# Ordering of the last batch's accumulating row writes: expert-level gating through the Vector engine and a new semaphore

A Trainium2 kernel in raw Bass, reviewed for correctness before it was run.

## The reference

~~~python
import numpy as np
import jax
import jax.numpy as jnp
def _softmax(x, axis=-1):
    return jax.nn.softmax(x, axis=axis)
def _gelu(x):
    return jax.nn.gelu(x, approximate=True)
def _silu(x):
    return jax.nn.silu(x)
def _sigmoid(x):
    return jax.nn.sigmoid(x)
def _layernorm(x, axis=-1, eps=1e-05):
    m = jnp.mean(x, axis=axis, keepdims=True)
    v = jnp.var(x, axis=axis, keepdims=True)
    return (x - m) / jnp.sqrt(v + eps)
def _scatter_add(tgt, idx, src, axis=0):
    return tgt.at[idx].add(src)
def _segment_sum(src, seg, n):
    return jax.ops.segment_sum(src, seg, n)
kernel_name = 'mk_seq_preln_d1_jaxref_r4_335a24'
def setup_inputs(seed: int=0):
    np.random.seed(seed)
    _w = jnp.asarray
    def _L0_attn_setup():
        import jax, jax.numpy as jnp
        from jax import lax
        import numpy as np
        D_MODEL, D_STATE, D_CONV, EXPAND = (256, 16, 4, 2)
        D_INNER = EXPAND * D_MODEL
        DT_RANK = D_MODEL // 16
        B_SZ, L_SEQ = (2, 512)
        def _selective_scan(u, dt, A, Bm, Cm, Dvec):
            def step(h, inputs):
                u_t, dt_t, B_t, C_t = inputs
                dA = jnp.exp(dt_t[:, :, None] * A[None])
                dBu = (dt_t * u_t)[:, :, None] * B_t[:, None, :]
                h = dA * h + dBu
                y = jnp.einsum('bdn,bn->bd', h, C_t)
                return (h, y)
            xs = (u.transpose(1, 0, 2), dt.transpose(1, 0, 2), Bm.transpose(1, 0, 2), Cm.transpose(1, 0, 2))
            h0 = jnp.zeros((u.shape[0], u.shape[2], A.shape[1]), u.dtype)
            _, ys = lax.scan(step, h0, xs)
            return ys.transpose(1, 0, 2) + u * Dvec
        key = jax.random.key(seed)
        ks = jax.random.split(key, 8)
        x = jax.random.normal(ks[0], (B_SZ, L_SEQ, D_MODEL), jnp.float32)
        inp = {'x': x, 'ln_g': jnp.ones((D_MODEL,), jnp.float32), 'ln_b': jnp.zeros((D_MODEL,), jnp.float32), 'W_in': jax.random.normal(ks[1], (2 * D_INNER, D_MODEL), jnp.float32) / np.sqrt(D_MODEL), 'conv_w': jax.random.normal(ks[2], (D_INNER, D_CONV), jnp.float32) / np.sqrt(D_CONV), 'conv_b': jnp.zeros((D_INNER,), jnp.float32), 'W_xp': jax.random.normal(ks[3], (DT_RANK + 2 * D_STATE, D_INNER), jnp.float32) / np.sqrt(D_INNER), 'W_dt': jax.random.normal(ks[4], (D_INNER, DT_RANK), jnp.float32) / np.sqrt(DT_RANK), 'b_dt': jax.random.normal(ks[5], (D_INNER,), jnp.float32) * 0.1 - 4.0, 'A_log': jnp.broadcast_to(jnp.log(jnp.arange(1, D_STATE + 1, dtype=jnp.float32)), (D_INNER, D_STATE)).copy(), 'D': jnp.ones((D_INNER,), jnp.float32), 'W_out': jax.random.normal(ks[6], (D_MODEL, D_INNER), jnp.float32) / np.sqrt(D_INNER)}
        return inp
    _L0_attn_in = _L0_attn_setup()
    def _L0_ffn_setup():
        import jax, jax.numpy as jnp
        import numpy as np
        EMBED = 256
        NUM_EXPERTS = 8
        TOP_K = 2
        key = jax.random.key(seed)
        ks = jax.random.split(key, 6)
        scale = EMBED ** (-0.5)
        return {'x': jax.random.normal(ks[0], (4, 1024, EMBED), jnp.float32), 'router_w': jax.random.normal(ks[1], (EMBED, NUM_EXPERTS), jnp.float32) * scale, 'router_b': jnp.zeros((NUM_EXPERTS,), jnp.float32), 'we_gate': jax.random.normal(ks[2], (NUM_EXPERTS, EMBED, EMBED), jnp.float32) * scale, 'we_up': jax.random.normal(ks[3], (NUM_EXPERTS, EMBED, EMBED), jnp.float32) * scale, 'we_down': jax.random.normal(ks[4], (NUM_EXPERTS, EMBED, EMBED), jnp.float32) * scale}
    _L0_ffn_in = _L0_ffn_setup()
    _d = {'L0_attn_x': _L0_attn_in['x'], 'L0_attn_ln_g': _L0_attn_in['ln_g'], 'L0_attn_ln_b': _L0_attn_in['ln_b'], 'L0_attn_W_in': _L0_attn_in['W_in'], 'L0_attn_conv_w': _L0_attn_in['conv_w'], 'L0_attn_conv_b': _L0_attn_in['conv_b'], 'L0_attn_W_xp': _L0_attn_in['W_xp'], 'L0_attn_W_dt': _L0_attn_in['W_dt'], 'L0_attn_b_dt': _L0_attn_in['b_dt'], 'L0_attn_A_log': _L0_attn_in['A_log'], 'L0_attn_D': _L0_attn_in['D'], 'L0_attn_W_out': _L0_attn_in['W_out'], 'L0_ffn_router_w': _L0_ffn_in['router_w'], 'L0_ffn_router_b': _L0_ffn_in['router_b'], 'L0_ffn_we_gate': _L0_ffn_in['we_gate'], 'L0_ffn_we_up': _L0_ffn_in['we_up'], 'L0_ffn_we_down': _L0_ffn_in['we_down']}
    _x0 = _d['L0_attn_x']
    _d['L0_attn_x'] = jax.random.normal(jax.random.fold_in(jax.random.key(seed), 1), (8, 1024, 256), dtype=_x0.dtype)
    del _x0
    return _d
def reference(L0_attn_x, L0_attn_ln_g, L0_attn_ln_b, L0_attn_W_in, L0_attn_conv_w, L0_attn_conv_b, L0_attn_W_xp, L0_attn_W_dt, L0_attn_b_dt, L0_attn_A_log, L0_attn_D, L0_attn_W_out, L0_ffn_router_w, L0_ffn_router_b, L0_ffn_we_gate, L0_ffn_we_up, L0_ffn_we_down):
    def _L0_attn_ref(x, ln_g, ln_b, W_in, conv_w, conv_b, W_xp, W_dt, b_dt, A_log, D, W_out):
        import jax, jax.numpy as jnp
        from jax import lax
        import numpy as np
        D_MODEL, D_STATE, D_CONV, EXPAND = (256, 16, 4, 2)
        D_INNER = EXPAND * D_MODEL
        DT_RANK = D_MODEL // 16
        B_SZ, L_SEQ = (2, 512)
        def _selective_scan(u, dt, A, Bm, Cm, Dvec):
            def step(h, inputs):
                u_t, dt_t, B_t, C_t = inputs
                dA = jnp.exp(dt_t[:, :, None] * A[None])
                dBu = (dt_t * u_t)[:, :, None] * B_t[:, None, :]
                h = dA * h + dBu
                y = jnp.einsum('bdn,bn->bd', h, C_t)
                return (h, y)
            xs = (u.transpose(1, 0, 2), dt.transpose(1, 0, 2), Bm.transpose(1, 0, 2), Cm.transpose(1, 0, 2))
            h0 = jnp.zeros((u.shape[0], u.shape[2], A.shape[1]), u.dtype)
            _, ys = lax.scan(step, h0, xs)
            return ys.transpose(1, 0, 2) + u * Dvec
        d_inner, d_conv = conv_w.shape
        dt_rank = W_dt.shape[1]
        d_state = A_log.shape[1]
        mu = jnp.mean(x, axis=-1, keepdims=True)
        var = jnp.mean(jnp.square(x - mu), axis=-1, keepdims=True)
        xn = (x - mu) * lax.rsqrt(var + 1e-05) * ln_g + ln_b
        xz = jnp.einsum('bld,ed->ble', xn, W_in)
        u, z = jnp.split(xz, 2, axis=-1)
        u_c = lax.conv_general_dilated(u.transpose(0, 2, 1), conv_w[:, None, :], window_strides=(1,), padding=[(d_conv - 1, 0)], feature_group_count=d_inner)
        u_c = jax.nn.silu((u_c + conv_b[None, :, None]).transpose(0, 2, 1))
        x_dbl = jnp.einsum('bld,ed->ble', u_c, W_xp)
        dt, Bm, Cm = jnp.split(x_dbl, [dt_rank, dt_rank + d_state], axis=-1)
        dt = jax.nn.softplus(jnp.einsum('blr,dr->bld', dt, W_dt) + b_dt)
        A = -jnp.exp(A_log)
        y = _selective_scan(u_c, dt, A, Bm, Cm, D)
        y = y * jax.nn.silu(z)
        out = jnp.einsum('ble,de->bld', y, W_out)
        return x + out
    def _L0_ffn_ref(x, router_w, router_b, we_gate, we_up, we_down):
        import jax, jax.numpy as jnp
        import numpy as np
        EMBED = 256
        NUM_EXPERTS = 8
        TOP_K = 2
        x_shape = x.shape
        x_flat = x.reshape(-1, x_shape[-1])
        num_tokens = x_flat.shape[0]
        router_logits = x_flat @ router_w + router_b
        topk_weights, topk_indices = jax.lax.top_k(router_logits, k=TOP_K)
        topk_weights = jax.nn.softmax(topk_weights, axis=-1)
        token_idx_mesh = jnp.repeat(jnp.arange(num_tokens), TOP_K)
        expert_idx_mesh = topk_indices.reshape(-1)
        sort_permutation = jnp.argsort(expert_idx_mesh)
        sorted_expert_idx = expert_idx_mesh[sort_permutation]
        sorted_token_idx = token_idx_mesh[sort_permutation]
        group_sizes = jnp.bincount(sorted_expert_idx, length=NUM_EXPERTS)
        sorted_tokens = x_flat[sorted_token_idx]
        ff_gate = jax.lax.ragged_dot(sorted_tokens, we_gate, group_sizes)
        ff_up = jax.lax.ragged_dot(sorted_tokens, we_up, group_sizes)
        activated = jax.nn.silu(ff_gate) * ff_up
        ff_out = jax.lax.ragged_dot(activated, we_down, group_sizes)
        sorted_weights = topk_weights.reshape(-1)[sort_permutation]
        ff_out = ff_out * sorted_weights[:, None]
        output_flat = jnp.zeros_like(x_flat).at[sorted_token_idx].add(ff_out)
        return output_flat.reshape(x_shape)
    x = L0_attn_x
    x = x + _L0_attn_ref(_layernorm(x, axis=-1), L0_attn_ln_g, L0_attn_ln_b, L0_attn_W_in, L0_attn_conv_w, L0_attn_conv_b, L0_attn_W_xp, L0_attn_W_dt, L0_attn_b_dt, L0_attn_A_log, L0_attn_D, L0_attn_W_out)
    x = x + _L0_ffn_ref(_layernorm(x, axis=-1), L0_ffn_router_w, L0_ffn_router_b, L0_ffn_we_gate, L0_ffn_we_up, L0_ffn_we_down)
    return x
_drawn_inputs = setup_inputs
def setup_inputs(seed=0):
    import zlib
    import numpy as np
    out = dict(_drawn_inputs(seed))
    spreads = {'L0_attn_ln_g': (1.0, 0.2),
     'L0_attn_ln_b': (0.0, 0.1),
     'L0_attn_conv_b': (0.0, 0.1),
     'L0_attn_D': (1.0, 0.6),
     'L0_ffn_router_b': (0.0, 0.8)}
    factors = {'L0_attn_b_dt': 64.0,
     'L0_attn_W_xp': 8.0,
     'L0_attn_W_dt': 8.0,
     'L0_attn_A_log': 2.717,
     'L0_ffn_router_w': 8.0,
     'L0_ffn_we_gate': 8.0,
     'L0_ffn_we_up': 8.0,
     'L0_ffn_we_down': 8.0}
    for name, (base, spread) in spreads.items():
        noise = np.random.default_rng([zlib.crc32(name.encode()), seed]).standard_normal(out[name].shape)
        drawn = base * np.exp(spread * noise) if base else spread * noise
        out[name] = jnp.asarray(drawn.astype(out[name].dtype))
    for name, factor in factors.items():
        out[name] = (out[name] * factor).astype(out[name].dtype)
    return out
~~~

## The kernel before

This version passed the check below.

Parts that the change does not touch are left out, as marked.

~~~python
from contextlib import ExitStack
import numpy as np
import concourse.bass as bass
from concourse import mybir
F32 = mybir.dt.float32
U32 = mybir.dt.uint32
ALU = mybir.AluOpType
ACT = mybir.ActivationFunctionType
AX_X = mybir.AxisListType.X
P = 128
BATCH, SEQ, DM = 8, 1024, 256
DI, NS, TAPS, RANK = 512, 16, 4, 16
NE = 8
T = 512
NQ = BATCH * SEQ // T
QT = T // P
DC = DM // P
CC = DI // P
R = 4
G = NS // R
J = P // 32
UN = CC * G
EPS = 1e-5
CAP = NQ * T + P
ZERO_PAGE = NE * CAP
ROWS = ZERO_PAGE + P
RW = DM + 2
NOWHERE = 4.0 * NQ * T
LAST = 3 * NE - 2
NTH = 16
FIRST = -UN - 7
SCATTER = 8
LG, PL, WT = 2, 13, 3
NX, NY = 7, 2
LATE_FROM = UN * NQ + 1
TILE_AT = [17, 20, 22, 24, 26, 28, 29, 31]
TAIL_AT = 9
class Batch:
    def __init__(self, q, before):
        self.q, self.b = q, q % 3
        self.ready = UN * (q + 1)
        self.nk = LAST if q == NQ - 1 else 2 * QT if q > 0 else 1
        self.tiles = before.tiles + before.nk if before else 0
        rows = [(k, t) for k in range(2) for t in range(QT)]
        a_slot = 2 if q >= NQ - 2 else 2
# ... lines 46 to 54 left out
ALL = []
for q in range(NQ):
    ALL.append(Batch(q, ALL[-1] if ALL else None))
TILES = 2 * QT * NQ + NE - 1
assert ALL[-1].tiles + ALL[-1].nk == TILES
NT, NK = QT * NQ, LAST
BEGINS = {}
for g in ALL:
    for k in range(g.nk):
        assert g.at[k] not in BEGINS and g.at[k] > max(BEGINS, default=-99)
        BEGINS[g.at[k]] = g, k
TOTAL_SLOTS = ALL[-1].at[-1] + 9
OWN = ALL[-1].tiles
NEW_ROWS = 15
def scattered(s):
    return [(g.q, k, t) for g in ALL for (k, t), at in g.scatter.items() if at == s]
def tiles_in(s, late=None):
    return [BEGINS[s]] if s in BEGINS and late in (None, s >= LATE_FROM) else []
MAKES = {(-21, 2): ["X0"], (-20, 1): ["X1"], (-20, 3): ["U0"], (-19, 4): ["U1"], (-17, 1): ["W0"], (-17, 2): ["W1"],
         (-14, 0): ["U2"], (-14, 1): ["U3"], (-12, 0): ["W2"], (-12, 4): ["W3"], (-11, 2): ["P0"], (-10, 3):
# ... lines 75 to 77 left out
TAKES = {(-20, 0): ["X0"], (-20, 2): ["X1"], (-19, 2): ["U0"], (-18, 0): ["U1"], (-17, 1): ["W0"], (-16, 1): ["W1"],
# ... lines 79 to 103 left out
TURNED, DOWN = [], []
for s in range(FIRST, TOTAL_SLOTS):
    for _ in tiles_in(s - 3, False):
        DOWN.append((s, len(TURNED)))
    for _ in tiles_in(s, False):
        TURNED.append((s, len(DOWN)))
RESULTS_BEFORE = [sum(d[0] < s for d in DOWN) for s, _ in TURNED]
TOKENS_BEFORE = [n for _, n in DOWN]
TOKENS_WITH = [sum(t[0] <= s for t in TURNED) for s, _ in DOWN]
LATE = len(TURNED)
RING = [item for s in range(FIRST, TOTAL_SLOTS) for place in range(5) for item in made_in(s, place)]
MADE = {item: k + 1 for k, item in enumerate(RING)}
TAKEN = {item: k + 1 for k, item in enumerate(RING)}
FIVE = sum(q == 0 and name[0] in "XUWPZ" or name == "D0" and q == 0 for q, name in RING)
assert all(q == 0 for q, _ in RING[:FIVE])
BANK = {item: k % 5 if k < FIVE else 0 for k, item in enumerate(RING)}
BEFORE = {}
for k, item in enumerate(RING):
    BEFORE[item] = next((o for o in reversed(RING[max(0, k - 5):k]) if BANK[o] == BANK[item]), None)
MADE_ALL, TAKEN_ALL = {}, {}
# ... lines 124 to 126 left out
def mamba_moe(nc, x, w_in, w_xp, w_dt, w_out, w_moe, chan, a_log, ln_gb, r_w, r_b, consts, out):
    with ExitStack() as ctx:
        def sb(name, shape, dt=F32):
            return ctx.enter_context(nc.sbuf_tensor(name, shape, dt))
        def ps(name, shape):
            return ctx.enter_context(nc.psum_tensor(name, shape, F32))
        def sem(name):
            return ctx.enter_context(nc.semaphore(name))
# ... lines 135 to 149 left out
        REPS = 9222
# ... lines 151 to 168 left out
        AT = 2 * P + 32 + 2 * NE
# ... lines 170 to 217 left out
        te_pad = sb("te_pad", [P, NE], U32)
        turn = sb("turn", [P, LAST], U32)
        xt = sb("xt", [P, NX, RW])
        xT = sb("xT", [P, 2, DC, P])
        yt = sb("yt", [P, NY, DM])
        FREE = 6 * DM * NE
        xt_own = lies(FREE, NEW_ROWS, RW)
        past2 = lies(FREE + NEW_ROWS * RW, LAST, NE + 2)
        turnf = lies(FREE + NEW_ROWS * RW + LAST * (NE + 2), LAST)
        yt_own = lies(REPS + 4 * J * T, LAST, DM)
        assert FREE + NEW_ROWS * RW + LAST * (NE + 3) <= REPS + 4 * J * T and LAST * DM <= 3 * J * T
        th = sb("th", [P, 2, DC, P])
        hT = sb("hT", [P, 2, DC, P])
# ... lines 231 to 237 left out
        bc_d = nc.dram_tensor("bc_d", (2 * NS, T), F32, kind="Internal").ap()
        dt_d = nc.dram_tensor("dt_d", (2, 2, CC, P, T), F32, kind="Internal").ap()
        sorted_x = nc.dram_tensor("sorted_x", (ROWS, RW), F32, kind="Internal").ap()
# ... lines 241 to 279 left out
        s_h3 = sem("s_h3")
        s_carry3 = sem("s_carry3")
        s_hp = sem("s_hp")
        s_ymm = sem("s_ymm")
        s_yg = sem("s_yg")
        s_x2w = sem("s_x2w")
        s_xf = sem("s_xf")
        s_lg = sem("s_lg")
        s_gap = sem("s_gap")
        s_ge = sem("s_ge")
        s_w12 = sem("s_w12")
        s_hot = sem("s_hot")
        s_place = sem("s_place")
        s_pos = sem("s_pos")
        s_past = sem("s_past")
        s_te = sem("s_te")
        s_sct = [[sem(f"s_sct{k}{i}") for i in range(2)] for k in range(2)]
        s_swap = sem("s_swap")
        s_xt = [sem(f"s_xt{i}") for i in range(NX)]
        s_wall = sem("s_wall")
        s_turn = sem("s_turn")
        s_th = sem("s_th")
        s_last = sem("s_last")
        s_wgu = [sem(f"s_wgu{i}") for i in range(2)]
        s_wdn = [sem(f"s_wdn{i}") for i in range(2)]
        s_ta = sem("s_ta")
        s_tg = sem("s_tg")
        s_td = sem("s_td")
        s_xv = sem("s_xv")
        s_yv = sem("s_yv")
        s_tanh = sem("s_tanh")
        s_ga = sem("s_ga")
        s_h = sem("s_h")
        s_add = sem("s_add")
        s_order = sem("s_order")
        s_token = sem("s_token")
        s_none = sem("s_none")
        s_state = sem("s_state")
        s_pad = sem("s_pad")
        s_tables = sem("s_tables")
        s_zero = sem("s_zero")
        x_v = x.rearrange("b (h i p) d -> (b h) p i d", h=SEQ // T, p=P)
        out_v = out.rearrange("b (h i p) d -> (b h) p i d", h=SEQ // T, p=P)
        out_rows = out.rearrange("b s d -> (b s) d")
        def wait(eng, s, value):
            if value > 0:
                eng.wait_ge(s, value)
        def rows_of(v):
            k = v - OWN
            return xt[:, v % NX, :] if k < 0 else xt_own[:, k, :] if k < NEW_ROWS else xt[:, k - NEW_ROWS, :]
        def result_of(v):
            return yt[:, v % NY, :] if v < OWN else yt_own[:, v - OWN, :]
        def by_parity(v):
            return 16 * (v // 2 + 1)
        def late_pg(v):
            return p_g[:, :, :].rearrange("p f t -> p (f t)") if v % 2 == 0 else yps[:, :]
        def gate(g, v):
            return late_pg(v)[:, 0:DM].rearrange("p (c t) -> p c t", t=P) if v >= LATE else p_g[:, 0:DC, :]
        def up(g, v):
            return late_pg(v)[:, DM:2 * DM].rearrange("p (c t) -> p c t", t=P) if v >= LATE else p_g[:, DC:2 * DC, :]
        def scattered_all(eng, k, q):
            eng.wait_ge(s_sct[k][q % 2], 16 * QT * (q // 2 + 1))
        def bank(q, name):
            k = BANK[q, name]
            return dA[:, k - 1, :] if k > 0 else ring[:, :]
        block = ctx.enter_context(nc.Block())
        @block.sync
        def _(sp):
            sp.dma_start(xs[:, 0], x_v[0]).then_inc(s_x[0], 16)
            skip = 2 * P + 32
            for dst, src in ((const_s[:, 0:skip], consts[:, 0:skip]), (const_s[:, skip:], consts[:, skip + P:]), (ln_s[:], ln_gb),
# ... lines 351 to 399 left out
            def tile_row(eng, g, k):
                return eng.value_load(tb[0:1, g.b, k:k + 1], min_val=0, max_val=ZERO_PAGE)
            def load_tile(g, k):
                v = g.tiles + k
                if k == 0:
                    scattered_all(sp, 0, g.q)
                    scattered_all(sp, 1, g.q)
                    sp.wait_ge(s_te, g.q + 1)
                    if g.q == NQ - 1:
                        sp.wait_ge(s_zero, 16 * (NE + 1))
                if v < OWN:
                    wait(sp, s_add, 16 * (v - NX + 1))
                elif k == 0:
                    sp.wait_ge(s_dbu, UN * NQ)
                    sp.wait_ge(s_exp, J * UN * NQ)
                elif k == NEW_ROWS:
                    sp.wait_ge(s_add, 16 * OWN)
                if v >= OWN:
                    sp.wait_ge(s_xt[v % NX], 16 * (v // NX))
                at = tile_row(sp, g, k)
                sp.dma_start(rows_of(v), sorted_x[bass.ds(at, P), :]).then_inc(s_xt[v % NX], 16)
            chosen = {}
            def load_expert(g, k):
                v = g.tiles + k
                sp.wait_ge(s_te, g.q + 1)
                e = chosen[v] = sp.value_load(te[0:1, g.b, k:k + 1], min_val=0, max_val=NE - 1)
                wait(sp, s_tg, v - 1)
                sp.dma_start(w_e[:, v % 2, 0:DC * 2 * DM],
                             w_moe[bass.ds(e, 1), :, 0:DC * 2 * DM].rearrange("a p n -> p (a n)")).then_inc(s_wgu[v % 2], 16)
            def load_down(g, k):
                v = g.tiles + k
                e = chosen.pop(v)
                wait(sp, s_td, v - 1)
                sp.dma_start(w_e[:, v % 2, DC * 2 * DM:DC * 3 * DM],
                             w_moe[bass.ds(e, 1), :, DC * 2 * DM:DC * 3 * DM].rearrange("a p n -> p (a n)")).then_inc(s_wdn[v % 2], 16)
            def no_tokens(e):
                sp.wait_ge(s_none, 2)
                if e < NE:
                    sp.wait_ge(s_pad, 1)
                    at = sp.value_load(te_pad[0:1, e:e + 1], min_val=0, max_val=ZERO_PAGE - T - P)
                    dst, n = sorted_x[bass.ds(at, T + P), :].rearrange("(k p) d -> p k d", p=P), (T + P) // P
                else:
# ... lines 442 to 457 left out
            for s in range(FIRST, TOTAL_SLOTS):
                q, n = s // UN, s % UN
                front = 0 <= q + 1 < NQ
                for p, k in pieces(s, (-4, -1, 1, 6), (-10, -1, 3, 6)):
                    store_dt(p, k)
                if q >= 0 and front and n == 7 or s == -13:
                    store_bc(q + 1)
                if n == 4 and 0 <= q - 1 < NQ:
                    store_x2(q - 1)
                if n == 4 and 2 <= q + 2 < NQ:
                    load_x(q + 2)
                for g, k in tiles_in(s - 1, False):
                    load_down(g, k)
                for g, k in tiles_in(s + 1):
                    load_tile(g, k)
                if q >= 0 and front and n >= 12:
                    load_b(q + 1, n - 12)
                if s == -12:
                    for g in range(G):
                        load_b(0, g)
                if q == NQ - 1 and n in (4, 5, 6, 7, 9, 10, 13, 14):
                    load_late((4, 5, 6, 7, 9, 10, 13, 14).index(n))
                if 0 <= q < NQ and n in (0, 4, 8):
                    load_rep(q, n // G + 1, (0, 1))
                if q >= 0 and front and n == 12 or s == -9:
                    load_rep(q + 1, 0, (0, 1))
                if 0 <= q < NQ and n - 1 in (0, 4, 8):
                    load_rep(q, (n - 1) // G + 1, (2, 3))
                if q >= 0 and front and n - 1 == 12 or s == -9:
                    load_rep(q + 1, 0, (2, 3))
                if n == 0 and 0 <= q < NQ:
                    load_c(q, G - 1)
                if front and n >= 13:
                    load_c(q + 1, n - 13)
                for g, k in tiles_in(s + 1, False):
                    load_expert(g, k)
                if q == NQ - 1:
                    for e, at in enumerate((11, 11, 12, 12, 13, 13, 14, 14, 15)):
                        if n == at:
                            no_tokens(e)
            sp.wait_ge(s_add, 16 * TILES)
            sp.wait_ge(s_x2w, 16 * NQ)
        @block.tensor
        def _(pe):
# ... lines 502 to 528 left out
            def dt_proj(q, c):
                pe.wait_ge(s_ract, TAKEN[q, "P0"])
                pe.matmul(bank(q, f"D{c}"), w_dt_s[:, c * P:(c + 1) * P], xd[:], start=True, stop=True).then_inc(s_ring, 1)
            def out_proj(q, a):
                pe.wait_ge(s_yg, CC * (q + 1))
                pe.wait_ge(s_xs, q + 1)
                for i in range(2 * a, 2 * a + 2):
                    for c in range(CC):
                        pe.matmul(ring[:, i % 2 * DM:i % 2 * DM + DM], sz[:, q % 2, c, i * P:(i + 1) * P],
                                  w_out_s[:, c, :], start=c == 0, stop=False)
                    last = pe.matmul(ring[:, i % 2 * DM:i % 2 * DM + DM], ident, xs[:, q % 3, i, :], start=False, stop=True)
                last.then_inc(s_ring, 1)
            def transpose_xf(q, c):
# ... lines 542 to 545 left out
            def router(q):
                pe.wait_ge(s_ract, TAKEN_ALL[q, "F"])
                pe.matmul(ring[:, 0:QT * NE].rearrange("p (i e) -> p i e", e=NE), const_s[0:1, 2 * P + 32 + NE:2 * P + 33 + NE].to_broadcast([1, P]),
                          rb_s[0:1, :].unsqueeze(1).to_broadcast([1, QT, NE]), start=True, stop=False, skip_group_check=True)
                for i in range(QT):
                    for c in range(DC):
                        last = pe.matmul(ring[:, i * NE:(i + 1) * NE], xfT[:, c, i * P:(i + 1) * P], rw_s[:, c, :],
                                         start=False, stop=c == DC - 1, skip_group_check=True)
                last.then_inc(s_ring, 1)
            def ranks(q):
# ... lines 556 to 559 left out
                rows = ring[:, 0:(n + 2) * NE].rearrange("p (i e) -> p i e", e=NE)
                pe.matmul(rows[:, 0:n + 1], ident, r5[:, n:n + 1, :].to_broadcast([P, n + 1, NE]), start=True, stop=False, skip_group_check=True)
                pe.matmul(rows[:, n + 1:n + 2], ident, r5[:, n + 1:n + 2, :], start=False, stop=False, skip_group_check=True)
                for k in range(2):
                    pe.matmul(rows[:, 0:n], before, hot[:, k, 0:n, :], start=False, stop=False, skip_group_check=True)
                    for i in range(n):
                        later = n + 1 - i
                        last = pe.matmul(rows[:, i + 1:n + 2], ones, hot[:, k, i:i + 1, :].to_broadcast([P, later, NE]),
                                         start=False, stop=k == 1 and i == n - 1, skip_group_check=True)
                last.then_inc(s_ring, 1)
            def make(item):
# ... lines 571 to 594 left out
            def weigh(u):
# ... lines 596 to 599 left out
                if g == 0:
                    wait(pe, s_yg, CC * q + c)
                    pe.matmul(yps[:], d_skip[:, c, :], uc[:, q % 2, c, :], start=True, stop=False, skip_group_check=True)
                pe.wait_ge(s_m2, u + 1)
                pe.wait_ge(s_hp, u + 1)
                for j in range(J):
                    last = pe.matmul(yps[32 * j:32 * j + 32, :], sumsel, hs[:, u % 3, j, :],
                                     start=False, stop=g == G - 1, skip_group_check=True)
                last.then_inc(s_ymm, 1)
            def down(g, k):
                v = g.tiles + k
                pe.wait_ge(s_h, v + 1)
                pe.wait_ge(s_wdn[v % 2], by_parity(v))
# ... lines 613 to 618 left out
            def tile_transpose(g, k):
                v = g.tiles + k
                pe.wait_ge(s_xt[v % NX], 16 * (v // NX + 1))
                wait(pe, s_xv, v)
# ... lines 623 to 626 left out
            def gate_up(g, k):
                v = g.tiles + k
                pe.wait_ge(s_xv, v + 1)
                pe.wait_ge(s_wgu[v % 2], by_parity(v))
# ... lines 631 to 636 left out
            def late_transpose(g, k):
                v = g.tiles + k
                pe.wait_ge(s_xt[v % NX], 16 * (v // NX + 1))
                if v == LATE:
# ... lines 641 to 647 left out
            def late_gate_up(g, k):
                v = g.tiles + k
                pe.wait_ge(s_te, g.q + 1)
                e = expert[v] = pe.value_load(te[0:1, g.b, k:k + 1], min_val=0, max_val=NE - 1)
                pe.wait_ge(s_xv, v + 1)
                if v == LATE:
# ... lines 654 to 660 left out
            def late_turn(g, k):
                v = g.tiles + k
                pe.wait_ge(s_h, v + 1)
                wait(pe, s_th, v - LATE - 1)
# ... lines 665 to 667 left out
            def late_down(g, k):
                v = g.tiles + k
                pe.wait_ge(s_th, v - LATE + 1)
                wait(pe, s_yv, v)
                e = expert.pop(v)
                for c in range(DC):
                    last = pe.matmul(p_a[:, DM:2 * DM], hT2[:, v % 2, c, :], arena[:, bass.ds(e * (6 * DM) + (4 + c) * DM, DM)],
                                     start=c == 0, stop=c == DC - 1)
                last.then_inc(s_td, 1)
            for s in range(FIRST, TOTAL_SLOTS):
                for g, k in tiles_in(s - 3, False):
                    down(g, k)
                for g, k in tiles_in(s - 4, True):
                    late_down(g, k)
                for g, k in tiles_in(s - 3, True):
                    late_turn(g, k)
                for item in made_in(s, 0):
                    make(item)
                if 0 < s <= UN * NQ:
                    weigh(s - 1)
                for g, k in tiles_in(s - 1, False):
                    gate_up(g, k)
                for g, k in tiles_in(s - 1, True):
                    late_gate_up(g, k)
                for item in made_in(s, 1):
                    make(item)
                for g, k in tiles_in(s, False):
                    tile_transpose(g, k)
                for g, k in tiles_in(s, True):
                    late_transpose(g, k)
                for item in made_in(s, 2):
                    make(item)
                for item in made_in(s, 3):
                    make(item)
                for item in made_in(s, 4):
                    make(item)
            pe.wait_ge(s_order, 3)
            pe.wait_ge(s_add, pe.value_load(turn[0:1, 5:6], min_val=16 * OWN, max_val=16 * TILES))
        @block.scalar
        def _(act):
            act.wait_ge(s_w, 80)
            act.wait_ge(s_init, 9)
            def decay_rates():
                act.wait_ge(s_w2, 96)
                act.activation(a_s[:], a_s[:], ACT.Exp).then_inc(s_a, 1)
                act.wait_ge(s_a, 1)
                act.activation(a_s[:], a_s[:], ACT.Copy, scale=-1.0).then_inc(s_a, 1)
                act.wait_ge(s_a, 2)
            def diagonals(c):
                for k in range(TAPS):
                    act.activation(d_conv[:, c, k, :], ident, ACT.Copy, scale=chan_s[:, c, k:k + 1]).then_inc(s_diag, 1)
                act.activation(d_skip[:, c, :], ident, ACT.Copy, scale=chan_s[:, c, TAPS + 2:TAPS + 3]).then_inc(s_diag, 1)
            def totals(q):
                act.wait_ge(s_x[q % 3], 16 * (q // 3 + 1))
                wait(act, s_rs[0], q)
                free(0, q)
                for i in range(QT):
                    last = act.activation(xn[:, i, :], xs[:, q % 3, i, :], ACT.Copy, scale=-1.0 / DM, accum_out=rst[:, 0, i, 11:12])
                last.then_inc(s_tot, 1)
            def free(k, q):
                if k == 0:
                    if q > 0:
                        act.wait_ge(s_ring, MADE_ALL[q - 1, "X"])
                    if q >= 3:
                        act.wait_ge(s_ring, MADE[q - 3, "R0"])
                elif q >= 2:
                    act.wait_ge(s_ring, MADE_ALL[q - 2, "F"])
                    scattered_all(act, 0, q - 2)
                    scattered_all(act, 1, q - 2)
            def squares(k, q):
                if k == 0:
                    act.wait_ge(s_tot, q + 1)
                else:
# ... lines 741 to 849 left out
            def decay(u, j):
# ... lines 851 to 855 left out
                wait(act, s_m01 if j < 2 else s_m2 if j == 2 else s_h3, u)
                if u > 0 and (u - 1) // UN % 2 == 0 and j != 3:
                    act.wait_ge(s_carry01 if j < 2 else s_carry2, UN * ((u - 1) // UN // 2) + (u - 1) % UN + 1)
                act.activation(dA[:, j, :], rep_dt[:, c % 2, j, :], ACT.Exp, scale=a_s[:, n, j:j + 1]).then_inc(s_exp, 1)
# ... lines 860 to 880 left out
            def take_xt(g, k):
                v = g.tiles + k
                act.wait_ge(s_ta, v + 1)
                wait(act, s_tg, v - 1)
                src = dA[:, 2 + v % 2, 0:DM] if v >= LATE else p_a[:, 0:DM]
                act.activation(xT[:, v % 2], src.rearrange("p (c t) -> p c t", t=P), ACT.Copy).then_inc(s_xv, 1)
            def take_y(g, k):
                v = g.tiles + k
                act.wait_ge(s_td, v + 1)
                if v < LATE:
                    wait(act, s_ta, TOKENS_WITH[v])
                if v < OWN:
                    wait(act, s_add, 16 * (v - NY + 1))
                elif k == 0:
                    act.wait_ge(s_ymm, UN * NQ)
                act.activation(result_of(v), p_a[:, DM:2 * DM], ACT.Copy, scale=rows_of(v)[:, DM:DM + 1]).then_inc(s_yv, 1)
            def late_take(g, k):
                v = g.tiles + k
                act.wait_ge(s_turn, v - LATE + 1)
                wait(act, s_td, v - 1)
                act.activation(hT2[:, v % 2], dA[:, v % 2, 0:DM].rearrange("p (c t) -> p c t", t=P), ACT.Copy).then_inc(s_th, 1)
            def tanh(g, k):
                v = g.tiles + k
                act.wait_ge(s_tg, v + 1)
                wait(act, s_h, v - 1)
                act.activation(th[:, v % 2], gate(g, v), ACT.Tanh, scale=0.5).then_inc(s_tanh, 1)
            diagonals(0)
            for s in range(FIRST, TOTAL_SLOTS):
# ... lines 909 to 913 left out
                for p in range(NQ):
                    if s == ALL[p].swap + 1:
                        second_weight(p)
                for g, k in tiles_in(s - 3, True):
                    late_take(g, k)
                for p in ahead(s, 9, -19):
                    totals(p)
                if 0 <= s < UN * NQ and q % 2 == 0:
                    keep01(s)
                if n == 3 and 0 <= q - 1 < NQ:
                    squares(1, q - 1)
                for g, k in tiles_in(s - 4, True):
                    take_y(g, k)
                if 0 <= s + 1 < UN * NQ:
# ... lines 928 to 939 left out
                if 0 <= s + 1 < UN * NQ:
                    decay(s + 1, 3)
                for g, k in tiles_in(s - 3, False):
                    take_y(g, k)
                for item in taken_in(s, 3):
                    take(item)
                if 0 <= s < UN * NQ and q % 2 == 0:
                    keep2(s)
                for item in taken_in(s, 4):
                    take(item)
                for g, k in tiles_in(s):
                    take_xt(g, k)
                if 0 <= s + 1 < UN * NQ:
                    decay(s + 1, 2)
                if 0 <= s < UN * NQ and q % 2 == 0:
                    keep3(s)
                for g, k in tiles_in(s - 1):
                    tanh(g, k)
                if n == 3 and 0 <= q - 1 < NQ:
                    norm_x2(q - 1)
                if s in (FIRST + 3, FIRST + 4, FIRST + 5):
# ... lines 961 to 964 left out
        def _(dve):
# ... lines 966 to 1036 left out
            def place(q):
# ... lines 1038 to 1060 left out
                dve.wait_ge(s_place, c)
                e = step_of(dve.tensor_tensor_scan(upto[:], ones_e.to_broadcast([P, NE + 1]), count_e[:], 0.0, ALU.mult, ALU.add))
                dve.wait_ge(s_place, e)
                f = step_of(dve.tensor_tensor(past[:, 0:nk, 0:NE + 1], upto[:].unsqueeze(1).to_broadcast([P, nk, NE + 1]),
                                              iota_k[:, 0:nk].unsqueeze(2).to_broadcast([P, nk, NE + 1]), ALU.is_le))
                g5 = step_of(dve.scalar_tensor_tensor(base[:, 1:NE + 1], upto[:, 0:NE], -float(P), head[:], ALU.mult, ALU.add))
                h = step_of(dve.tensor_scalar(some[:], upto[:], float(nk), None, ALU.min))
                dve.wait_ge(s_place, g5)
                i = step_of(dve.tensor_tensor(step[:, 0:NE + 1], base[:, 1:NE + 2], base[:, 0:NE + 1], ALU.subtract))
                dve.wait_ge(s_place, f)
                dve.tensor_reduce(tef[:, 0:nk], past[:, 0:nk, 1:NE], AX_X, ALU.add).then_inc(s_past, 1)
                dve.wait_ge(s_place, h)
                j = step_of(dve.tensor_tensor(taken[:], some[:, 1:NE + 1], some[:, 0:NE], ALU.subtract))
                dve.wait_ge(s_place, i)
                dve.wait_ge(s_past, q + 1)
                starts = past2 if last else past
                if last:
                    dve.wait_ge(s_dbu, UN * NQ)
                    dve.wait_ge(s_exp, J * UN * NQ)
                k = step_of(dve.tensor_tensor(starts[:, 0:nk], past[:, 0:nk], step[:].unsqueeze(1).to_broadcast([P, nk, NE + 2]), ALU.mult))
                dve.wait_ge(s_place, j)
                dve.scalar_tensor_tensor(r5[:, QT + 1, :], taken[:], -float(P), r5[:, QT + 1, :], ALU.mult, ALU.add).then_inc(s_state, 1)
                dve.tensor_copy(te[:, g.b, 0:nk], tef[:, 0:nk])
                dve.wait_ge(s_place, k)
                m = step_of(dve.tensor_reduce(tbf[:, 0:nk], starts[:, 0:nk], AX_X, ALU.add))
                dve.wait_ge(s_place, m)
                dve.tensor_scalar(tb[:, g.b, 0:nk], tbf[:, 0:nk], float(ZERO_PAGE), None, ALU.min).then_inc(s_te, 1)
                assert done[0] == PL * (q + 1)
                if last:
                    dve.tensor_tensor(past[:, :, 1:NE + 1], past[:, :, 1:NE + 1],
                                      count_e[:, 1:NE + 1].unsqueeze(1).to_broadcast([P, LAST, NE]), ALU.mult).then_inc(s_order, 1)
                    dve.wait_ge(s_order, 1)
                    dve.tensor_reduce(turnf, past[:, :, 1:NE + 1], AX_X, ALU.add).then_inc(s_order, 1)
                    dve.wait_ge(s_order, 2)
                    dve.tensor_scalar(turn[:], turnf, 16.0, 16.0 * OWN, ALU.mult, ALU.add).then_inc(s_order, 1)
            def activate(g, k):
                v = g.tiles + k
                dve.wait_ge(s_tanh, v + 1)
                dve.scalar_tensor_tensor(th[:, v % 2], th[:, v % 2], 1.0, gate(g, v), ALU.add, ALU.mult).then_inc(s_ga, 1)
                dve.wait_ge(s_ga, v + 1)
                if v < LATE + 2:
                    wait(dve, s_td, v - 1)
                else:
                    dve.wait_ge(s_turn, v - LATE - 1)
                dve.tensor_tensor(hT[:, v % 2], th[:, v % 2], up(g, v), ALU.mult).then_inc(s_h, 1)
            for s in range(FIRST, TOTAL_SLOTS):
                q, n = s // UN, s % UN
                unit = 0 <= s < UN * NQ
                tail = 0 <= q - 1 < NQ
                if unit:
                    unit_first(s)
                if unit:
                    unit_third(s)
                for p in range(NQ):
                    if s == UN * (p + 1) + 8:
                        weights(p)
                        place(p)
                if unit:
                    unit_second(s)
                for g, k in tiles_in(s - 2):
                    activate(g, k)
                if unit:
                    unit_last(s)
                if unit and n in (4, 8, 12):
                    gated(q, n // G - 1)
                if tail and n == 0:
                    gated(q - 1, CC - 1)
                if n == 6 and tail:
                    route(q - 1)
                if s == FIRST + 4:
                    tables()
        @block.gpsimd
        def _(pool):
            pool.memset(base[:, 0:1], 0.0).then_inc(s_init, 1)
            pool.memset(base[:, NE + 1:NE + 2], float(ZERO_PAGE)).then_inc(s_init, 1)
            pool.memset(step[:, NE + 1:NE + 2], 1.0).then_inc(s_init, 1)
            pool.memset(count_e[:, 0:1], 0.0).then_inc(s_init, 1)
            pool.memset(xd[:], 0.0).then_inc(s_init, 1)
            pool.memset(nhalf[:], -0.5).then_inc(s_init, 1)
            pool.memset(one[:], 1.0).then_inc(s_init, 1)
            pool.memset(mshare[:], -1.0 / DM).then_inc(s_init, 1)
            pool.memset(zero3[:], 0.0).then_inc(s_init, 1)
            pool.wait_ge(s_init, 9)
            def deviation(q):
                count = [3 * q]
                def then(ins):
                    ins.then_inc(s_pow[0], 1)
                    count[0] += 1
                    pool.wait_ge(s_pow[0], count[0])
                def cols(i):
                    return rst[:, 0, :, i:i + 2]
                pool.wait_ge(s_sq[0], q + 1)
                wait(pool, s_xs, q)
                pool.tensor_scalar(rst[:, 0, :, 0], square[:, 0], 1.0 / DM, EPS, ALU.mult, ALU.add)
                then(pool.tensor_scalar(rst[:, 0, :, 1], square[:, 0], (1.0 + EPS) / DM, EPS * EPS, ALU.mult, ALU.add))
                then(pool.tensor_tensor(cols(4), cols(0), nhalf[:, 0:2].unsqueeze(1).to_broadcast([P, QT, 2]), ALU.pow))
                then(pool.tensor_tensor(cols(6), cols(4), rst[:, 0, :, 11:12].to_broadcast([P, QT, 2]), ALU.mult))
# ... lines 1158 to 1182 left out
                end = T - 1 if q % 2 == 0 else T
                pool.tensor_tensor(hs[:, u % 3, 3, 0:end], hs[:, u % 3, 3, 0:end], c_bc[:, g, 0:end], ALU.mult).then_inc(s_hp, 1)
            def round_off(q, c):
                pool.wait_ge(s_s, CC * q + c + 1)
                pool.tensor_tensor(t_s[:], t_s[:], dtub[:, c % 2, :], ALU.add).then_inc(s_t, 1)
            def less_lost(q, c):
                v = CC * q + c
                pool.wait_ge(s_l, v + 1)
                pool.wait_ge(s_t, v + 1)
                pool.tensor_tensor(dtub[:, c % 2, :], dtub[:, c % 2, :], t_s[:], ALU.add).then_inc(s_sub, 1)
            def plus_relu(q, c):
                v = CC * q + c
                pool.wait_ge(s_sub, v + 1)
                pool.tensor_tensor(dtb[:, c % 2, :], dtb[:, c % 2, :], dtub[:, c % 2, :], ALU.add).then_inc(s_sp, 1)
            def dtu(q, c):
                pool.wait_ge(s_sp, CC * q + c + 1)
                pool.wait_ge(s_uc, q + 1)
                pool.tensor_tensor(dtub[:, c % 2, :], dtb[:, c % 2, :], uc[:, q % 2, c, :], ALU.mult).then_inc(s_dt, 1)
            def scatter(q, k, t):
                pool.wait_ge(s_pos, q + 1)
                pool.wait_ge(s_w12, WT * (q + 1))
                pool.wait_ge(s_token, q + 1)
                if k == 1:
                    pool.wait_ge(s_swap, q + 1)
                if q == NQ - 1:
                    pool.wait_ge(s_zero, 16 * (NE + 1))
                pool.indirect_dma_start(out=sorted_x, out_offset=bass.IndirectOffsetOnAxis(ap=pos[:, q % 2, k, t:t + 1], axis=0),
                                        in_=xf[:, q % 2, t, :], in_offset=None).then_inc(s_sct[k][q % 2], 16)
            def add_rows(g, k):
                v = g.tiles + k
                pool.wait_ge(s_yv, v + 1)
                pool.wait_ge(s_x2w, 16 * (g.q + 1))
                if v <= OWN:
                    wait(pool, s_add, 16 * v)
                else:
                    pool.wait_ge(s_order, 3)
                    pool.wait_ge(s_add, 16 * v)
                number = rows_of(v)[:, DM + 1:DM + 2].bitcast(U32)
                pool.indirect_dma_start(out=out_rows, out_offset=bass.IndirectOffsetOnAxis(ap=number, axis=0), in_=result_of(v), in_offset=None,
                                        bounds_check=NQ * T - 1, oob_is_err=False, compute_op=ALU.add).then_inc(s_add, 16)
            def no_token():
                pool.wait_ge(s_ring, MADE_ALL[NQ - 2, "O"])
                pool.memset(nothing, 0.0).then_inc(s_none, 1)
                pool.wait_ge(s_none, 1)
                pool.memset(nothing[:, DM + 1:DM + 2].bitcast(U32), int(NOWHERE)).then_inc(s_none, 1)
            for s in range(FIRST, TOTAL_SLOTS):
                q, n = s // UN, s % UN
                if 0 <= s + 1 < UN * NQ:
                    drive(s + 1)
                for g, k in tiles_in(s - 4, False):
                    add_rows(g, k)
                for g, k in tiles_in(s - 5, True):
                    add_rows(g, k)
                for p, k, t in scattered(s):
                    scatter(p, k, t)
                for p in ahead(s, 10, -16):
                    deviation(p)
                if 0 <= s < UN * NQ:
                    weigh(s)
                if n == 3 and 0 <= q - 1 < NQ:
                    deviation2(q - 1)
                if s == UN * (NQ - 1) + 8:
                    no_token()
                for p, k in pieces(s, (-8, -3, 0, 2), (-11, -1, 1, 2)):
                    less_lost(p, k)
                if n == 2 and 0 <= q - 1 < NQ:
                    mean(q - 1)
                for p, k in pieces(s, (-7, -2, 0, 4), (-11, -1, 1, 4)):
                    plus_relu(p, k)
                for p, k in pieces(s, (-9, -4, -1, 1), (-12, -3, 0, 1)):
                    round_off(p, k)
                for p, k in pieces(s, (-6, -2, 0, 4), (-11, -1, 1, 4)):
# ... lines 1255 to 1257 left out
def kernel(**inputs):
# ... lines 1259 to 1274 left out
    consts = np.concatenate([np.eye(P), lane[:, None] % 32 == np.arange(32)[None, :],
                             lane[:, None] < lane[None, :], np.ones((P, P)), np.tile(np.arange(NE), (P, 1)),
                             np.ones((P, NE)), np.tile(P * np.arange(NT), (P, 1)), np.tile(np.arange(NK), (P, 1))],
# ... lines 1278 to 1294 left out
    args = [nc.dram_tensor(f"in_{k}", a.shape, mybir.dt.from_np(a.dtype), kind="ExternalInput").ap()
            for k, a in arrays.items()]
    args.append(nc.dram_tensor("out_0", (BATCH, SEQ, DM), F32, kind="ExternalOutput").ap())
# ... lines 1298 to 1303 left out
~~~

## The change

The last batch's 22 expert tiles each end in an indirect DMA that adds 128 rows into `out`. Until now each add waited for the one before it. Tiles of one expert never share a token, so the change lets them overlap and makes a tile wait only until the tiles of earlier experts have landed. The Vector engine loads that threshold from `turn`, waits on `s_add`, and passes permission to GpSimd through `s_go`; the trial wait at the end of the tensor queue is removed.

~~~diff
--- before.py
+++ after.py
@@ -311,8 +311,9 @@
         s_ga = sem("s_ga")
         s_h = sem("s_h")
         s_add = sem("s_add")
         s_order = sem("s_order")
+        s_go = sem("s_go")
         s_token = sem("s_token")
         s_none = sem("s_none")
         s_state = sem("s_state")
         s_pad = sem("s_pad")
@@ -700,10 +701,8 @@
                 for item in made_in(s, 3):
                     make(item)
                 for item in made_in(s, 4):
                     make(item)
-            pe.wait_ge(s_order, 3)
-            pe.wait_ge(s_add, pe.value_load(turn[0:1, 5:6], min_val=16 * OWN, max_val=16 * TILES))
         @block.scalar
         def _(act):
             act.wait_ge(s_w, 80)
             act.wait_ge(s_init, 9)
@@ -1092,8 +1091,13 @@
                     dve.wait_ge(s_order, 1)
                     dve.tensor_reduce(turnf, past[:, :, 1:NE + 1], AX_X, ALU.add).then_inc(s_order, 1)
                     dve.wait_ge(s_order, 2)
                     dve.tensor_scalar(turn[:], turnf, 16.0, 16.0 * OWN, ALU.mult, ALU.add).then_inc(s_order, 1)
+            def may_add(k):
+                if k == 1:
+                    dve.wait_ge(s_order, 3)
+                dve.wait_ge(s_add, dve.value_load(turn[0:1, k:k + 1], min_val=16 * OWN, max_val=16 * TILES))
+                dve.tensor_copy(past2[:, k, 0:1], turnf[:, k:k + 1]).then_inc(s_go, 1)
             def activate(g, k):
                 v = g.tiles + k
                 dve.wait_ge(s_tanh, v + 1)
                 dve.scalar_tensor_tensor(th[:, v % 2], th[:, v % 2], 1.0, gate(g, v), ALU.add, ALU.mult).then_inc(s_ga, 1)
@@ -1118,8 +1122,11 @@
                 if unit:
                     unit_second(s)
                 for g, k in tiles_in(s - 2):
                     activate(g, k)
+                for g, k in tiles_in(s - 5, True):
+                    if g.tiles == OWN and k > 0:
+                        may_add(k)
                 if unit:
                     unit_last(s)
                 if unit and n in (4, 8, 12):
                     gated(q, n // G - 1)
@@ -1214,10 +1221,9 @@
                 pool.wait_ge(s_x2w, 16 * (g.q + 1))
                 if v <= OWN:
                     wait(pool, s_add, 16 * v)
                 else:
-                    pool.wait_ge(s_order, 3)
-                    pool.wait_ge(s_add, 16 * v)
+                    pool.wait_ge(s_go, k)
                 number = rows_of(v)[:, DM + 1:DM + 2].bitcast(U32)
                 pool.indirect_dma_start(out=out_rows, out_offset=bass.IndirectOffsetOnAxis(ap=number, axis=0), in_=result_of(v), in_offset=None,
                                         bounds_check=NQ * T - 1, oob_is_err=False, compute_op=ALU.add).then_inc(s_add, 16)
             def no_token():
~~~

## The check

The check is the build for the chip, then a run in the instruction-level simulator with its race detector on. The run must end, and the outputs must be finite and agree with the reference within bounds. The ways it can end:

A. it passes
B. a data race: two accesses to the same memory (SBUF, PSUM or DRAM) that nothing orders, a PSUM bank conflict among them
C. a semaphore race: a wait that different increments can meet, or an increment or clear that is not ordered with a wait and can change what the wait sees
D. deadlock or hang: instructions wait on each other for ever, whether the build finds the cycle, the simulator stops, or the run times out
E. NaN or inf turns up in an output or on the way
F. wrong values: finite, but they differ from the reference by more than the check allows
G. a read of memory that was never written or still holds another tile's data, or an access out of bounds
H. the build refuses the kernel: no space, an operand or instruction that the hardware rules do not allow, or a check of the builder such as low-precision accumulation
I. the chip stops the program with an error

## The review, before the run

**Constants.** T=512, so NQ=16. TILES = 2·4·16+7 = 135, LAST = 22 and OWN = 113. `turn` lies between 16·113=1808 and 16·135=2160, inside the bounds given to `value_load`.

**Threshold.** `past[k,j]` is 1 where `upto[j] <= k`. Multiplying by `count_e` and summing over j=1..NE gives the tiles of all experts finished before k. So `turn[k]` = 16·(OWN+f), where f is the first tile of k's expert. The in-place multiply runs after `tef` and `starts` have read `past` (`s_past`, `s_place` waits). `s_order` 1, 2, 3 order the remaining steps.

**Adds to `out`.** This place deserves the least trust, because the adds now overlap.
- Tiles of one expert hold different tokens, since top-2 picks distinct experts.
- Padding rows carry `NOWHERE` and are dropped by `bounds_check`.
- Zero-page tiles come after every real tile, because `past[k,NE]` is then 1. They overlap only each other and write nothing. A detector that counted dropped rows would object here.
- Across experts, tile l waits for 16·(OWN+l), exactly the total issued so far, so every earlier add has landed.
- The four scatters of one k into `sorted_x` per batch already run with no order among themselves, so unordered indirect writes to distinct rows were accepted before.

**Shared `s_add`.**
- Up to v=OWN the chain stays serial (`if v <= OWN`).
- For k=f+1 the Vector engine waits for a value it already saw at k=f. When k=f is tile 0, that value is 16·OWN, which the serial chain reaches.
- For the next expert the threshold is the full sum, because GpSimd cannot issue tile l before `s_go` reaches l. No mixture of partial increments can meet it.
- The sync engine's wait for 16·OWN at `k == NEW_ROWS` has a unique prefix, and its last wait for 16·TILES is the total.

**`s_go`.** `may_add` runs for k=1..21 of the group with `g.tiles == OWN`, one increment each, in order. GpSimd waits for `s_go >= k`, where k = v−OWN. The last trip, at slot `at[-1]+5`, is inside `TOTAL_SLOTS = at[-1]+9`. The increment sits on a `tensor_copy` issued after the wait, so GpSimd inherits the order with the earlier adds.

**Deadlock.** `may_add(k)` stands at slot `at[k]+5` and at most needs add k−1. That add needs `activate(k-1)` at slot `at[k-1]+2`, the turn and down matmuls by `at[k-1]+4`, and `take_y`. Every activation those queues need on the way precedes `may_add(k)` in the Vector queue. `take_y` for v≥OWN does not wait on `s_add`, and add k−1 needs only permission k−1, already given. No cycle.

**Buffers.**
- `rows_of(v)` and `result_of(v)` give each last-batch tile its own space: 15 rows in `xt_own`, 7 in `xt`, 22 in `yt_own`. Overlapping adds therefore meet no reuse.
- The copy writes `past2[:, k, 0:1]`, last read by the `tbf` reduction, which `s_place` covers. Each k has its own column.
- `turnf` is only read afterwards. `xt_own`, `past2` and `turnf` are disjoint and end at 12288+3870+242 = 16400, below 17414. Expert weights end at `FREE`.
- `turn` is read by the Vector sequencer only after `dve.wait_ge(s_order, 3)` at k=1, and later loads follow in program order.

**Build.** Both sides of the copy are [P,1] fp32 in SBUF. A loaded register as a wait value already built on the tensor queue. One more semaphore stays, on the visible count, below the 256 on the core, of which some are reserved. Removing the tensor queue's last waits takes away no ordering.

**Numerics.** Additions to one row stay in expert order. Nothing new can produce NaN.

Chances: A 80%, B 7%, C 4%, D 3%, E 0.5%, F 2%, G 1%, H 2%, I 0.5%.

Forecast: A.

## The result

The version passed the check. It also gave the right result on a Trainium2 chip.

## An earlier try

An earlier version of this change failed with a data race:

~~~text
RaceCondition: Single-core race (core 0)
READ(arena) without proper synchronization with prior op WRITE(arena) which is Pool instruction #1171, but this READ is only synchronized with Pool instructions through #1153.
Prior Instruction I-34658 :  PL TensorScalarPtr wait:S[s_add]>=R[Pool_tmp_load_turn_34648] out=[dt.float32@arena_set+16378:[[23558, 128], [1, 1]]] in=[dt.float32@arena_set+16378:[[23558, 128], [1, 1]], 1] op0=AluOpType.mult reverse0=False op1=AluOpType.bypass reverse1=False apply_transpose=False is_tensor_scalar_addr=False is_scalar_tensor_tensor=False is_tensor_tensor_scan=False negate_second_output=False  update:S[s_none]++1
Current Instruction I-34675 :  PL TensorScalarPtr wait:S[s_add]>=R[Pool_tmp_load_turn_34665] out=[dt.float32@arena_set+16378:[[23558, 128], [1, 1]]] in=[dt.float32@arena_set+16378:[[23558, 128], [1, 1]], 1] op0=AluOpType.mult reverse0=False op1=AluOpType.bypass reverse1=False apply_transpose=False is_tensor_scalar_addr=False is_scalar_tensor_tensor=False is_tensor_tensor_scan=False negate_second_output=False  update:S[s_none]++1
~~~

From that version to this one:

~~~diff
--- before.py
+++ after.py
@@ -306,18 +306,19 @@
         s_tg = sem("s_tg")
         s_td = sem("s_td")
         s_xv = sem("s_xv")
         s_yv = sem("s_yv")
         s_tanh = sem("s_tanh")
         s_ga = sem("s_ga")
         s_h = sem("s_h")
         s_add = sem("s_add")
         s_order = sem("s_order")
+        s_go = sem("s_go")
         s_token = sem("s_token")
         s_none = sem("s_none")
         s_state = sem("s_state")
         s_pad = sem("s_pad")
         s_tables = sem("s_tables")
         s_zero = sem("s_zero")
         x_v = x.rearrange("b (h i p) d -> (b h) p i d", h=SEQ // T, p=P)
         out_v = out.rearrange("b (h i p) d -> (b h) p i d", h=SEQ // T, p=P)
         out_rows = out.rearrange("b s d -> (b s) d")
@@ -1085,18 +1086,23 @@
                 dve.tensor_scalar(tb[:, g.b, 0:nk], tbf[:, 0:nk], float(ZERO_PAGE), None, ALU.min).then_inc(s_te, 1)
                 assert done[0] == PL * (q + 1)
                 if last:
                     dve.tensor_tensor(past[:, :, 1:NE + 1], past[:, :, 1:NE + 1],
                                       count_e[:, 1:NE + 1].unsqueeze(1).to_broadcast([P, LAST, NE]), ALU.mult).then_inc(s_order, 1)
                     dve.wait_ge(s_order, 1)
                     dve.tensor_reduce(turnf, past[:, :, 1:NE + 1], AX_X, ALU.add).then_inc(s_order, 1)
                     dve.wait_ge(s_order, 2)
                     dve.tensor_scalar(turn[:], turnf, 16.0, 16.0 * OWN, ALU.mult, ALU.add).then_inc(s_order, 1)
+            def may_add(k):
+                if k == 1:
+                    dve.wait_ge(s_order, 3)
+                dve.wait_ge(s_add, dve.value_load(turn[0:1, k:k + 1], min_val=16 * OWN, max_val=16 * TILES))
+                dve.tensor_copy(past2[:, k, 0:1], turnf[:, k:k + 1]).then_inc(s_go, 1)
             def activate(g, k):
                 v = g.tiles + k
                 dve.wait_ge(s_tanh, v + 1)
                 dve.scalar_tensor_tensor(th[:, v % 2], th[:, v % 2], 1.0, gate(g, v), ALU.add, ALU.mult).then_inc(s_ga, 1)
                 dve.wait_ge(s_ga, v + 1)
                 if v < LATE + 2:
                     wait(dve, s_td, v - 1)
                 else:
                     dve.wait_ge(s_turn, v - LATE - 1)
@@ -1111,18 +1117,21 @@
                     unit_third(s)
                 for p in range(NQ):
                     if s == UN * (p + 1) + 8:
                         weights(p)
                         place(p)
                 if unit:
                     unit_second(s)
                 for g, k in tiles_in(s - 2):
                     activate(g, k)
+                for g, k in tiles_in(s - 5, True):
+                    if g.tiles == OWN and k > 0:
+                        may_add(k)
                 if unit:
                     unit_last(s)
                 if unit and n in (4, 8, 12):
                     gated(q, n // G - 1)
                 if tail and n == 0:
                     gated(q - 1, CC - 1)
                 if n == 6 and tail:
                     route(q - 1)
                 if s == FIRST + 4:
@@ -1207,21 +1216,19 @@
                 pool.indirect_dma_start(out=sorted_x, out_offset=bass.IndirectOffsetOnAxis(ap=pos[:, q % 2, k, t:t + 1], axis=0),
                                         in_=xf[:, q % 2, t, :], in_offset=None).then_inc(s_sct[k][q % 2], 16)
             def add_rows(g, k):
                 v = g.tiles + k
                 pool.wait_ge(s_yv, v + 1)
                 pool.wait_ge(s_x2w, 16 * (g.q + 1))
                 if v <= OWN:
                     wait(pool, s_add, 16 * v)
                 else:
-                    pool.wait_ge(s_order, 3)
-                    pool.wait_ge(s_add, pool.value_load(turn[0:1, k:k + 1], min_val=16 * OWN, max_val=16 * TILES))
-                    pool.tensor_scalar(turnf[:, 0:1], turnf[:, 0:1], 1.0, None, ALU.mult).then_inc(s_none, 1)
+                    pool.wait_ge(s_go, k)
                 number = rows_of(v)[:, DM + 1:DM + 2].bitcast(U32)
                 pool.indirect_dma_start(out=out_rows, out_offset=bass.IndirectOffsetOnAxis(ap=number, axis=0), in_=result_of(v), in_offset=None,
                                         bounds_check=NQ * T - 1, oob_is_err=False, compute_op=ALU.add).then_inc(s_add, 16)
             def no_token():
                 pool.wait_ge(s_ring, MADE_ALL[NQ - 2, "O"])
                 pool.memset(nothing, 0.0).then_inc(s_none, 1)
                 pool.wait_ge(s_none, 1)
                 pool.memset(nothing[:, DM + 1:DM + 2].bitcast(U32), int(NOWHERE)).then_inc(s_none, 1)
             for s in range(FIRST, TOTAL_SLOTS):
~~~

## Which parts matter

Each of these was run through the same check:

- the change without its part at lines 704 to 705 (from `pe.wait_ge(s_order, 3)`) of the kernel before: passed the check
- the change without its part at lines 1218 to 1219 (from `pool.wait_ge(s_order, 3)`) of the kernel before: passed the check

## Why

**Gate instruction.** The earlier try decides this place. There the GpSimd queue loaded the threshold, waited on `s_add`, then ran `pool.tensor_scalar(turnf[:, 0:1], turnf[:, 0:1], 1.0, None, ALU.mult)`. The tool names `arena_set+16378` as both output and input of both instructions. By the code, 12288 + 15·258 + 22·10 = 16378, which is column 0 of `turnf`.

Each gate therefore read what the previous gate had written. The increments on `s_none` were not waited for between them, and the wait each gate carried was on `s_add`. The detector found the read ordered with GpSimd instructions only through #1153, while the write was #1171.

The passing version has `dve.tensor_copy(past2[:, k, 0:1], turnf[:, k:k + 1]).then_inc(s_go, 1)`. It reads `turnf`, whose only visible write is followed by `dve.wait_ge(s_order, 2)`. It writes a column that belongs to one k. The earlier reader of `past2` is the `tbf` reduction, which `dve.wait_ge(s_place, m)` closes. Successive gates share no written byte, so they need no wait on each other.

The fix changed both the engine and the operands. Distinct columns on GpSimd, or an in-place gate on Vector, were not run.

**Overlapping adds to `out`.** The Trainium skill, "DMA: Bandwidth & Descriptors", says an accumulating DMA reads its destination and writes later, and another write landing in between is lost. Two adds in flight must therefore not share a row. By the code, `turn[k]` is 16·(OWN + f), with f the first tile of k's expert. Tiles that overlap belong to one expert, or are zero-page tiles past the last expert, which hold only padding rows; an expert holds a token at most once. Padding rows carry 32768, above the bound `NQ * T - 1` = 8191, and are dropped. A threshold one tile lower at an expert boundary would let two experts add to the same row (not run).

**Shared `s_add`.** With several adds in flight, a partial count could stand for the wrong tiles. At k = f the threshold equals everything issued, because GpSimd needs `pool.wait_ge(s_go, k)` first. Later tiles of the expert repeat a threshold that has already been met. When f = 0 the value is 16·113 = 1808, and `wait(pool, s_add, 16 * v)` holds the add of v = OWN until that count is reached.

**Counts and cycles.** `may_add` runs for k = 1..21 and raises `s_go` once each, in order. GpSimd waits until `s_go` reaches k. `may_add(k)` stands at slot `at[k]+5` of the Vector queue. It needs adds up to k−1, whose activations stand at `at[k-1]+2` or earlier in that queue. `take_y` waits on `s_add` only for `v < OWN`. The run ended, which agrees. Without the increments the wait for `s_go` could never be met (not run).

**Runs with a part left out.** Keeping the tensor queue's final waits passed, so their removal is neither needed nor harmful for the check. Keeping the serial wait in `add_rows`, with the Vector gates still present, passed too. The gates are thus harmless on their own, and the overlap is not needed for the check.

**Not settled.** The runs do not show whether the detector compares the actual rows of indirect adds or leaves them unordered without complaint. The thresholds depend on the routing of the inputs, and other routings are not shown. Several lines, among them the start of `place`, are left out above.

## On a chip

A simulator pass leaves open whether overlapping accumulating DMAs lose additions in hardware, which the Trainium skill ("DMA: Bandwidth & Descriptors") describes for writes to the same bytes. The code keeps rows in flight distinct, and the chip run shown gave the right result. That other expert loads and timings come out right rests on the code alone.

## The review in hindsight

The forecast was right. Two steps decided it. The first was the derivation that `turn[k]` equals 16·(OWN+f), so that the wait at an expert's first tile covers every add issued so far. The second was "Each k has its own column" together with "`turnf` is only read afterwards". The second is exactly the property the earlier try lacked when it raced on `turnf[:, 0:1]`.

One support is weak. The review took the `sorted_x` scatters as a sign that "unordered indirect writes to distinct rows were accepted before". Those are plain writes, while the adds read and then write `out`, so the precedent does not carry over by itself. The argument from distinct tokens carries it, and the pass agrees.

The review named the overlapping adds as the place of least trust. Only the gate's scratch operand is shown to have failed, in the earlier try, and the review cleared it in a few lines with the right reason.

## What to carry to other kernels

When a register-valued wait is carried by a small dummy instruction, check that instruction's own operands: give each trip its own output and an input nobody rewrites, because an in-place dummy with no wait between trips can race with its previous trip even on one engine. When accumulating DMAs are allowed to overlap, show that the ones in flight touch different rows, and that each threshold on their shared semaphore is either the full count that can have been issued before that wait passes or a value that an earlier such wait already covered.
